# A change to a kernel

A Trainium2 kernel in raw Bass. Each change is traced through the code before it is run; then its result is given, and at the end why.

## The inputs

From the reference program:

~~~python
kernel_name = 'mk_gnn_ffn_d2_gnn_r32_6ed72a'
~~~

The reference program's inputs, by name, type and shape:

~~~text
x: float32 [3125, 256]
src: int32 [50000]
dst: int32 [50000]
edge_attr_3: float32 [50000, 3]
edge_type_64: int32 [50000]
L0_gnn_query_emb: float32 [256]
L0_gnn_Wq: float32 [256, 256]
L0_gnn_bq: float32 [256]
L0_gnn_Wk: float32 [256, 256]
L0_gnn_bk: float32 [256]
L0_gnn_Wv: float32 [256, 256]
L0_gnn_bv: float32 [256]
L0_gnn_rel_w: float32 [64, 64]
L0_gnn_Wo: float32 [256, 256]
L0_gnn_bo: float32 [256]
L0_gnn_gamma: float32 [256]
L0_gnn_beta: float32 [256]
L0_ffn_attention_mask: float32 [8, 1, 1, 128]
L0_ffn_wr: float32 [256, 1]
L0_ffn_br: float32 [1]
L0_ffn_w1: float32 [256, 1024]
L0_ffn_b1: float32 [1024]
L0_ffn_w2: float32 [1024, 256]
L0_ffn_b2: float32 [256]
L1_gnn_lin_src_w0: float32 [64, 64]
L1_gnn_lin_src_w1: float32 [64, 64]
L1_gnn_lin_dst_w0: float32 [64, 64]
L1_gnn_lin_dst_w1: float32 [64, 64]
L1_gnn_tp1_w00: float32 [64, 64]
L1_gnn_tp1_w11: float32 [64, 64]
L1_gnn_tp1_w01: float32 [64, 64]
L1_gnn_tp1_w10: float32 [64, 64]
L1_gnn_tp2_w00: float32 [64, 64]
L1_gnn_tp2_w11: float32 [64, 64]
L1_gnn_tp2_w01: float32 [64, 64]
L1_gnn_tp2_w10: float32 [64, 64]
L1_gnn_lin_hidden_w0: float32 [64, 64]
L1_gnn_lin_hidden_w1: float32 [64, 64]
L1_gnn_lin_scalar_w: float32 [64, 64]
L1_ffn_Wr: float32 [256, 8]
L1_ffn_W1s: float32 [256, 1024]
L1_ffn_b1s: float32 [1024]
L1_ffn_W2s: float32 [1024, 256]
L1_ffn_b2s: float32 [256]
L1_ffn_W1p: float32 [8, 256, 1024]
L1_ffn_b1p: float32 [8, 1024]
L1_ffn_W2p: float32 [8, 1024, 256]
L1_ffn_b2p: float32 [8, 256]
~~~

## The kernel

This version passes the check below. Parts that the changes do not touch are left out, as marked.

~~~python
from contextlib import ExitStack
import numpy as np
import concourse.bass as bass
from concourse import mybir
ALU = mybir.AluOpType
ACT = mybir.ActivationFunctionType
F32 = mybir.dt.float32
BF16 = mybir.dt.bfloat16
I32 = mybir.dt.int32
U32 = mybir.dt.uint32
AX = mybir.AxisListType
ds = bass.ds
N = 3125
E = 50000
D = 256
P = 125
NT = N // P
# ... lines 18 to 21 left out
EP = 128
U = 4
CH = U * P
SORT_STEPS = E // CH
T = -(-((E + NT * (EP - 1)) // EP) // (2 * U)) * 2 * U
STEPS = T // U
# ... lines 28 to 44 left out
        self.nc, self.ctx = nc, ctx
# ... lines 46 to 52 left out
class Chain:
    def __init__(self, eng, sem):
        self.eng, self.sem, self.n = eng, sem, 0
    def __call__(self, ins):
        self.n += 1
        ins.then_inc(self.sem, 1)
# ... lines 59 to 89 left out
def build_sort(nc, m, a):
    with ExitStack() as ctx:
# ... lines 92 to 103 left out
        with ExitStack() as c1:
            def sb1(name, shape, dt=F32):
                return c1.enter_context(nc.sbuf_tensor(name, shape, dt))
# ... lines 107 to 113 left out
            ps = [c1.enter_context(nc.psum_tensor(f"ps_f{i}", [P, 512], F32)) for i in range(8)]
# ... lines 115 to 181 left out
        with ExitStack() as c1:
            sem1 = Sems(nc, c1)
            ps_hist = c1.enter_context(nc.psum_tensor("ps_hist", [P, 512], F32))
            ps_sum = c1.enter_context(nc.psum_tensor("ps_sum", [P, 512], F32))
            ps_pre = c1.enter_context(nc.psum_tensor("ps_pre", [P, 512], F32))
# ... lines 187 to 195 left out
            s_ch = sem1("s_pre_ch")
            s_sum = sem1("s_sum")
            block = c1.enter_context(nc.Block())
            @block.vector
            def _(dve):
                def hot(step, b):
                    dve.tensor_tensor(lo_hot[b][:, :, :], m.iota[0:P, None, 0:P].to_broadcast([P, U, P]),
                                      lo[:, ds(step * U, U), None].to_broadcast([P, U, P]), ALU.is_equal
                                      ).then_inc(s_made, 1)
                hot(0, 0)
                hot(1, 1)
                with dve.Fori(1, SORT_STEPS // 2) as it:
                    for b in range(2):
                        dve.wait_ge(s_used, 2 * it + b - 1)
                        hot(2 * it + b, b)
                ch = Chain(dve, s_ch)
                dve.wait_ge(s_hist, 1)
                ch(dve.tensor_copy(hist[:, :], ps_hist[:, 0:NT]))
                dve.wait_ge(s_sum, 1)
# ... lines 215 to 225 left out
                ch(dve.tensor_reduce(of_tile[:, :], passed[:, :, :], AX.X, ALU.add))
                ch(dve.tensor_scalar(of_tile[:, :], of_tile[:, :], float(NT - 1), None, ALU.min))
                ch(dve.tensor_copy(m.node_tile[0:1, 0:T], of_tile[:, :]))
            @block.tensor
            def _(pe):
                def count(step, b, start_, stop_):
                    for u in range(U):
                        last = pe.matmul(ps_hist[:, 0:NT], lo_hot[b][:, u, :], hi_hot[:, step * U + u, :],
# ... lines 234 to 238 left out
                count(0, 0, True, False)
                pe.wait_ge(s_made, 2)
                count(1, 1, False, False)
                with pe.Fori(1, SORT_STEPS // 2) as it:
                    for b in range(2):
                        pe.wait_ge(s_made, 2 * it + b + 1)
                        count(2 * it + b, b, False, False)
                pe.wait_ge(s_used, SORT_STEPS)
                pe.sem_inc(s_hist, 1)
                pe.wait_ge(s_ch, 1)
                pe.matmul(ps_sum[:, 0:NT], m.ones[0:P, 0:P], hist[:, :], start=True, stop=True)
                pe.matmul(ps_pre[:, 0:NT], m.after[0:P, 0:P], hist[:, :], start=True, stop=True).then_inc(s_sum, 1)
        with ExitStack() as c1:
            sem1 = Sems(nc, c1)
            def sb1(name, shape, dt=F32):
                return c1.enter_context(nc.sbuf_tensor(name, shape, dt))
# ... lines 255 to 263 left out
            ps_dst = [c1.enter_context(nc.psum_tensor(f"ps_dst{b}", [P, 512], F32)) for b in range(2)]
            ps_lo = [c1.enter_context(nc.psum_tensor(f"ps_lo{b}", [P, 512], F32)) for b in range(2)]
            ps_base = [c1.enter_context(nc.psum_tensor(f"ps_base{b}", [P, 512], F32)) for b in range(2)]
            ps_cnt = [c1.enter_context(nc.psum_tensor(f"ps_cnt{b}", [P, 512], F32)) for b in range(2)]
# ... lines 268 to 282 left out
            def _(sp):
                sp.sem_inc(s_rows, 2)
# ... lines 285 to 290 left out
            def _(pe):
                def spread(s, it, b):
                    pe.wait_ge(s_rowl[b], 16 * it + 16)
                    if not (known(s) and s < 2):
# ... lines 295 to 317 left out
            def _(dve):
# ... lines 319 to 324 left out
                dve.sem_inc(s_run, 1)
                dve.sem_inc(s_place, 1)
                dve.wait_ge(s_mask, 5)
                def prepare(s, b):
                    dve.wait_ge(s_rows, s + 3)
                    if not (known(s) and s < 1):
# ... lines 331 to 343 left out
                def settle(s, it, b):
# ... lines 345 to 349 left out
                    dve.tensor_reduce(base[b][:, :], picked[b][:, :, :], AX.X, ALU.add).then_inc(s_base, 1)
                    dve.wait_ge(s_base, s + 1)
                    dve.wait_ge(s_rank, s + 1)
                    if not (known(it) and it < 1):
# ... lines 354 to 367 left out
            def _(act):
                def pack(s, it, b):
                    if not known(it):
# ... lines 371 to 378 left out
            def _(pool):
                with pool.Fori(0, SORT_STEPS // 2) as it:
                    for b in range(2):
                        s = 2 * it + b
                        pool.wait_ge(s_place, s + 2)
                        pool.sem_inc(s_go, 1)
                        pool.wait_ge(s_recs, s + 1)
                        pool.sem_inc(s_go, 1)
# ... lines 387 to 393 left out
def build_reload(nc, m):
    with ExitStack() as ctx:
        sem = Sems(nc, ctx)
        s_rec = [sem(f"s_recl{i}") for i in range(4)]
        s_ch = sem("s_vec")
# ... lines 399 to 409 left out
        def _(act):
            for i in range(1, 4, 2):
                act.dma_start(m.rec[:, cut[i]:cut[i + 1], :], view[:, cut[i]:cut[i + 1], :]).then_inc(s_rec[i], 16)
            act.wait_ge(s_ch, 3)
            act.activation(n2[:, :], n2[:, :], ACT.Sqrt).then_inc(s_sq, 1)
        @block.vector
        def _(dve):
            for i in range(4):
                dve.wait_ge(s_rec[i], 16)
            ch = Chain(dve, s_ch)
# ... lines 420 to 422 left out
            ch(dve.tensor_reduce(n2[:, :], sq[:, :, :], AX.X, ALU.add))
            dve.wait_ge(s_sq, 1)
            ch(dve.tensor_scalar(n2[:, :], n2[:, :], 1e-12, None, ALU.add))
            ch(dve.reciprocal(n2[:, :], n2[:, :]))
            ch(dve.tensor_tensor(m.unit[:, :, :], vec, n2[:, :, None].to_broadcast([EP, TX, 3]), ALU.mult))
            ch(dve.tensor_tensor(sq[:, :, :], m.unit[:, :, :], m.unit[:, :, :], ALU.mult))
            ch(dve.tensor_reduce(m.unit2[:, :], sq[:, :, :], AX.X, ALU.add))
@stage
def layer_norm(nc, m, tag, x, y, gamma=None, beta=None):
    with ExitStack() as ctx:
# ... lines 433 to 438 left out
        s_ch = sem(f"s_ch_{tag}")
        block = ctx.enter_context(nc.Block())
        @block.vector
        def _(dve):
# ... lines 443 to 446 left out
            ch = Chain(dve, s_ch)
# ... lines 448 to 455 left out
            ch(dve.reciprocal(rs[:, :], rs[:, :]))
# ... lines 457 to 462 left out
        def _(act):
            act.wait_ge(s_ch, 5)
            act.activation(rs[:, :], rs[:, :], ACT.Sqrt).then_inc(s_sq, 1)
@stage
def add_all(nc, tag, pairs):
    with ExitStack() as ctx:
        s_ch = Sems(nc, ctx)(f"s_add_{tag}")
        block = ctx.enter_context(nc.Block())
        @block.vector
        def _(dve):
            ch = Chain(dve, s_ch)
# ... lines 474 to 476 left out
def project(nc, m, tag, prepare, weights, width, finish, keep=None, halves=2, own=0):
    NW = len(weights)
    with ExitStack() as ctx:
# ... lines 480 to 482 left out
        ps_t = ctx.enter_context(nc.psum_tensor(f"ps_t_{tag}", [128, 6, 256], F32))
        ps_o = ctx.enter_context(nc.psum_tensor(f"ps_o_{tag}", [128, 6, 256], F32))
# ... lines 485 to 492 left out
        def _(dve):
            dve.sem_inc(s_tr, 1)
            with dve.Fori(0, NG) as g:
                count = [0]
                def ch(ins):
                    count[0] += 1
                    ins.then_inc(s_own, 1)
                    dve.wait_ge(s_own, g * own + count[0])
                dve.wait_ge(s_tr, g + 1)
                prepare(dve, g, rows, ch).then_inc(s_prep, 1)
                for c in range(NW):
                    dve.wait_ge(s_mm, NW * g + c + 1)
                    finish(dve, g, c, ps_o[0:P, 0:G, 0:width], ch).then_inc(s_fin, 1)
                assert count[0] == own
        @block.tensor
        def _(pe):
            pe.sem_inc(s_evac, 1)
            pe.sem_inc(s_fin, 1)
            with pe.Fori(0, NG) as g:
# ... lines 512 to 519 left out
                for c, w in enumerate(weights):
                    pe.wait_ge(s_fin, NW * g + c + 1)
                    for u in range(G):
                        for k in range(halves):
                            last = pe.matmul(ps_o[0:P, u, 0:width], rows_t[:, u, k, :], w[:, k, :],
# ... lines 525 to 536 left out
def known(s):
    return isinstance(s, int)
@stage
def build_scores(nc, m):
    with ExitStack() as ctx:
# ... lines 542 to 544 left out
        R = 4
        idx = [sb(f"a_idx{r}", [EP, U], U32) for r in range(R)]
        k_rows = [m.spare[:, r * U * D:(r + 1) * U * D].rearrange("p (u d) -> p u d", u=U) for r in range(R)]
        hot = [sb(f"a_hot{b}", [EP, U, P], BF16) for b in range(2)]
# ... lines 549 to 553 left out
        ps_q = [ctx.enter_context(nc.psum_tensor(f"a_psq{b}", [EP, U, D], F32)) for b in range(2)]
        ps_t = [ctx.enter_context(nc.psum_tensor(f"a_pst{b}", [128, 2, U, EP], BF16)) for b in range(2)]
        ps_r = [ctx.enter_context(nc.psum_tensor(f"a_psr{b}", [EP, 2 * U, HD], F32)) for b in range(2)]
# ... lines 557 to 564 left out
        s_prod = sem("a_prod")
        s_sum = sem("a_sum")
        block = ctx.enter_context(nc.Block())
        @block.gpsimd
        def _(pool):
            def gather(s, r):
                pool.wait_ge(s_idx, s + 1)
                pool.sem_inc(s_go, 1)
                if not (known(s) and s < R):
                    pool.wait_ge(s_kmod, s - R + 1)
                    pool.sem_inc(s_go, 1)
# ... lines 576 to 581 left out
            with pool.Fori(1, STEPS // R) as it:
# ... lines 583 to 585 left out
        def _(act):
            def index(s, r):
                act.activation(idx[r][:, :], m.src[:, ds(s * U, U)], ACT.Copy).then_inc(s_idx, 1)
            def turned(s, b):
                act.wait_ge(s_tr, s + 1)
                if not (known(s) and s < 2):
# ... lines 592 to 598 left out
            with act.Fori(1, STEPS // R) as it:
# ... lines 600 to 604 left out
        def _(pe):
            def turn(s, b):
                pe.wait_ge(s_hot, s + 1)
                if not (known(s) and s < 2):
                    pe.wait_ge(s_ev, s - 1)
                for u in range(U):
                    pe.transpose(ps_t[b][0:P, 0, u, :], hot[b][:, u, :], m.ident_b[:, :])
                    last = pe.transpose(ps_t[b][0:NREL, 1, u, :], rel_hot[b][:, u, :], m.ident_b[:, :])
                last.then_inc(s_tr, 1)
            def expand(s, b):
                pe.wait_ge(s_ev, s + 1)
                if not (known(s) and s < 2):
                    pe.wait_ge(s_prod, s - 1)
                for u in range(U):
                    j = pe.value_load(m.node_tile[0:1, ds(s * U + u, 1)], min_val=0, max_val=NT - 1)
# ... lines 620 to 625 left out
            with pe.Fori(0, (STEPS - 2) // 2) as it:
# ... lines 627 to 629 left out
            expand(STEPS - 1, 1)
        @block.vector
        def _(dve):
            def make(s, b):
                if not (known(s) and s < 2):
                    dve.wait_ge(s_tr, s - 1)
                dve.tensor_tensor(hot[b][:, :, :], m.iota[:, None, 0:P].to_broadcast([EP, U, P]),
# ... lines 637 to 640 left out
            def score(s, it, r):
# ... lines 642 to 644 left out
                dve.wait_ge(s_sum, s + 1)
# ... lines 646 to 649 left out
                dve.tensor_tensor(prod[b][:, :, :], kmod[b][:, :, :], ps_q[b][:, :, :], ALU.mult).then_inc(s_prod, 1)
                dve.wait_ge(s_prod, s + 1)
                dve.tensor_reduce(m.s[:, ds(s * U, U), :].rearrange("p u h -> p (u h)"),
                                  prod[b].rearrange("p u (h d) -> p (u h) d", h=H), AX.X, ALU.add).then_inc(s_sum, 1)
            dve.sem_inc(s_sum, 1)
            make(0, 0)
            make(1, 1)
            with dve.Fori(0, STEPS // R - 1) as it:
# ... lines 658 to 660 left out
            for r in range(R):
                if r < R - 2:
                    make(STEPS - R + r + 2, r % 2)
                score(STEPS - R + r, STEPS // R - 1, r)
@stage
def build_weights(nc, m):
    with ExitStack() as ctx:
# ... lines 668 to 679 left out
        spare = m.agg[0:1, :, :].rearrange("p j c -> p (j c)")
        er = spare[:, 0:4 * W].rearrange("p (c w) -> p c w", c=4)
        link = sb("x_link", [1, W + H])
        both = spare[:, 4 * W:6 * W].rearrange("p (c w) -> p c w", c=2)
# ... lines 684 to 688 left out
        NBK = -(-W // 512)
        ps_a = ctx.enter_context(nc.psum_tensor("x_psa", [128, NBK * 512], F32))
        ps_b = ctx.enter_context(nc.psum_tensor("x_psb", [128, NBK * 512], F32))
        s_ch = sem("x_ch")
# ... lines 693 to 698 left out
        def _(dve):
            ch = Chain(dve, s_ch)
# ... lines 701 to 704 left out
            ch(dve.tensor_copy(st[:, :], ps_a[:, 0:W]))
# ... lines 706 to 719 left out
            ch(dve.tensor_copy(ends_t[:, :], ps_a[0:4 * NBLK, 0:128]))
# ... lines 721 to 738 left out
            ch(dve.tensor_copy(cc.rearrange("p c b -> p (c b)"), ps_a[:, 0:2 * NBLK]))
# ... lines 740 to 751 left out
        def _(pe):
            flat = m.s[:, 0:T, :].rearrange("p t h -> p (t h)")
            dflat = dst4.rearrange("p t h -> p (t h)")
            pe.wait_ge(s_ch, marks["dst4"])
            for b in range(NBLK):
                c = slice(b * 128, (b + 1) * 128)
                pe.transpose(ps_a[:, c], flat[:, c], m.ident[:, :])
                last = pe.transpose(ps_b[:, c], dflat[:, c], m.ident[:, :])
            last.then_inc(s_pe, 1)
            pe.wait_ge(s_ch, marks["ends"])
            pe.transpose(ps_a[0:4 * NBLK, 0:128], ends.rearrange("p c b -> p (c b)"), m.ident[:, :]).then_inc(s_pe, 1)
            pe.wait_ge(s_d[3], 16)
            pe.transpose(ps_a[:, 0:2 * NBLK], carry_t[:, :], m.ident[0:2 * NBLK, 0:2 * NBLK]).then_inc(s_pe, 1)
            pe.wait_ge(s_ch, marks["max"])
# ... lines 766 to 770 left out
        def _(sp):
            sp.wait_ge(s_ch, marks["ends_t"])
# ... lines 773 to 775 left out
            sp.wait_ge(s_ch, marks["carry"])
# ... lines 777 to 780 left out
        def _(act):
            act.wait_ge(s_ch, marks["sub"])
            act.activation(m.s[:, 0:T, :], m.s[:, 0:T, :], ACT.Exp).then_inc(s_fin, 1)
@stage
def build_values(nc, m):
    WD = D + H
    with ExitStack() as ctx:
# ... lines 788 to 790 left out
        R = 4
        idx = [sb(f"b_idx{r}", [EP, U], U32) for r in range(R)]
        v_rows = [sb(f"b_v{r}", [EP, U, D]) for r in range(R)]
        hot = [sb(f"b_hot{b}", [EP, U, P]) for b in range(2)]
        msg = [sb(f"b_msg{b}", [EP, U, WD]) for b in range(2)]
        ps = [ctx.enter_context(nc.psum_tensor(f"b_ps{i}", [P, 512], F32)) for i in range(2 * U)]
# ... lines 797 to 799 left out
        s_msg = sem("b_msg")
# ... lines 801 to 805 left out
        def _(pool):
            def gather(s, r):
                pool.wait_ge(s_idx, s + 1)
                pool.sem_inc(s_go, 1)
                if not (known(s) and s < R):
                    pool.wait_ge(s_msg, s - R + 1)
                    pool.sem_inc(s_go, 1)
# ... lines 813 to 818 left out
            with pool.Fori(1, STEPS // R) as it:
# ... lines 820 to 822 left out
        def _(act):
# ... lines 824 to 827 left out
            with act.Fori(1, STEPS // R) as it:
                for r in range(R):
                    act.wait_ge(s_msg, R * it + r - R + 1)
                    index(R * it + r, r)
        @block.tensor
        def _(pe):
            def body(s, b):
                pe.wait_ge(s_msg, s + 1)
                if not (known(s) and s < 2):
                    pe.wait_ge(s_add, s - 1)
                for u in range(U):
                    last = pe.matmul(ps[b * U + u][:, 0:WD], hot[b][:, u, :], msg[b][:, u, :], start=True, stop=True)
# ... lines 840 to 842 left out
            with pe.Fori(1, STEPS // 2) as it:
# ... lines 844 to 846 left out
        def _(dve):
            def make(s, it, r):
                b = r % 2
                if not (known(s) and s < 2):
                    dve.wait_ge(s_mm, s - 1)
                dve.tensor_tensor(hot[b][:, :, :], m.iota[:, None, 0:P].to_broadcast([EP, U, P]),
                                  m.rec[:, ds(s * U, U), R_LO:R_LO + 1].to_broadcast([EP, U, P]), ALU.is_equal)
                dve.tensor_copy(msg[b][:, :, D:WD], m.s[:, ds(s * U, U), :])
                dve.wait_ge(s_v[r], 16 * U * it + 16 * U)
                dve.tensor_tensor(msg[b][:, :, 0:D].rearrange("p u (h d) -> p u h d", h=H),
                                  v_rows[r].rearrange("p u (h d) -> p u h d", h=H),
                                  m.s[:, ds(s * U, U), :, None].to_broadcast([EP, U, H, HD]), ALU.mult
                                  ).then_inc(s_msg, 1)
            def add(s, b):
                dve.wait_ge(s_mm, s + 1)
                for u in range(U):
                    j = dve.value_load(m.node_tile[0:1, ds(s * U + u, 1)], min_val=0, max_val=NT - 1)
                    if not (known(s) and s == 0 and u == 0):
                        dve.wait_ge(s_zero, s * U + u + 1)
                    last = dve.tensor_tensor(m.agg[:, j, 0:WD], m.agg[:, j, 0:WD], ps[b * U + u][:, 0:WD], ALU.add)
                    last.then_inc(s_zero, 1)
                dve.wait_ge(s_zero, s * U + U + 1)
                dve.sem_inc(s_add, 1)
            dve.memset(m.agg[:, :, :], 0.0).then_inc(s_zero, 1)
            make(0, 0, 0)
            dve.wait_ge(s_zero, 1)
            for r in range(1, R):
                make(r, 0, r)
                add(r - 1, (r - 1) % 2)
            with dve.Fori(1, STEPS // R) as it:
                for r in range(R):
                    make(R * it + r, it, r)
                    add(R * it + r - 1, (r - 1) % 2)
            add(STEPS - 1, 1)
# ... lines 881 to 887 stand in the diff
        def sb(name, shape, dt=F32):
            return ctx.enter_context(nc.sbuf_tensor(name, shape, dt))
        idx = [sb(f"g_idx{r}", [EP, U], U32) for r in range(R)]
        rows = [sb(f"g_rows{r}", [EP, U, 64 + D]) for r in range(R)]
        xr = sb("g_xr", [EP, U, 64, 3])
        ut = [sb(f"g_ut{b}", [128, U, EP]) for b in range(2)]
        lk = [sb(f"g_lk{b}", [64, U, EP]) for b in range(2)]
        mx = sb("g_mx", [EP, U])
        nm = sb("g_nm", [EP, U])
        ex = sb("g_ex", [EP, U, 64])
        z = sb("g_z", [EP, U])
        en = sb("g_en", [EP, U])
        rz = sb("g_rz", [EP, U])
        al = sb("g_al", [EP, U])
        ar = sb("g_ar", [EP, U, 3])
        t1 = sb("g_t1", [EP, U, 64])
        o = [sb(f"g_o{b}", [EP, U, 192]) for b in range(2)]
        hot = [sb(f"g_hot{b}", [EP, U, P]) for b in range(2)]
# ... lines 906 to 914 stand in the diff
        s_xr = sem("g_xr")
        s_y = sem("g_y")
        s_tr = sem("g_tr")
        s_ut = sem("g_ut")
        s_h = sem("g_h")
        s_lk = sem("g_lk")
        s_out = sem("g_out")
        s_o = sem("g_o")
        s_nm = sem("g_nm")
        s_ex = sem("g_ex")
        s_al = sem("g_al")
        s_xm = sem("g_xm")
        s_hot = sem("g_hot")
        s_msg = sem("g_msg")
        s_prod = sem("g_prod")
        s_sum = sem("g_sum")
        s_ch = sem("g_ch")
        block = ctx.enter_context(nc.Block())
        @block.gpsimd
        def _(pool):
            def gather(s, r):
                pool.wait_ge(s_idx, s + 1)
                pool.sem_inc(s_go, 1)
                if not (known(s) and s < R):
                    pool.wait_ge(s_xm, s - R + 1)
                    pool.sem_inc(s_go, 1)
# ... lines 941 to 946 left out
            with pool.Fori(1, STEPS // R) as it:
                for r in range(R):
                    gather(R * it + r, r)
            for r in range(3):
                gather(STEPS + r, r)
            for r in range(3):
                pool.wait_ge(s_x[r], 16 * U * (STEPS // R + 1))
        @block.scalar
        def _(act):
            def index(s, r):
                act.activation(idx[r][:, :], m.src[:, ds(s * U, U)], ACT.Copy).then_inc(s_idx, 1)
            def turned(s, b):
                act.wait_ge(s_tr, s + 1)
                act.activation(ut[b][:, :, :], ps_t[:, :, :], ACT.Copy).then_inc(s_ut, 1)
            def relu(s, b):
                act.wait_ge(s_h, s + 1)
                act.activation(lk[b][:, :, :], ps_h[:, :, :], ACT.Relu).then_inc(s_lk, 1)
            def take(s, b):
                act.wait_ge(s_out, s + 1)
                act.activation(o[b][:, :, :], ps_o[:, :, 0:192], ACT.Copy).then_inc(s_o, 1)
            def exps(s, b):
# ... lines 968 to 974 stand in the diff
                index(s, s)
            turned(0, 0)
            relu(0, 0)
            take(0, 0)
            turned(1, 1)
            relu(1, 1)
            exps(0, 0)
            with act.Fori(0, STEPS // R) as it:
                for r in range(R):
                    s, b = R * it + r, r % 2
                    turned(s + 2, b)
                    act.wait_ge(s_al, s + 1)
                    act.wait_ge(s_prod, s * U + U)
                    for u in range(U):
                        last = act.activation(msg[b][:, u, 64:256], rows[r][:, u, 128:320], ACT.Copy,
                                              scale=al[:, u:u + 1])
# ... lines 991 to 994 left out
                    act.wait_ge(s_x[r], 16 * U * it + 16 * U)
                    index(s + R, r)
        @block.tensor
        def _(pe):
            def turn(s, r):
                pe.wait_ge(s_y, s + 2)
                for u in range(U):
                    last = pe.transpose(ps_t[:, u, :], rows[r][:, u, 0:128], m.ident[:, :])
                last.then_inc(s_tr, 1)
            def hidden(s, b):
                pe.wait_ge(s_ut, s + 1)
                pe.matmul(ps_h.rearrange("p u e -> p (u e)"), m.w_h[:, :],
# ... lines 1007 to 1019 stand in the diff
            hidden(0, 0)
            out(0, 0)
            turn(1, 1)
            hidden(1, 1)
            with pe.Fori(0, STEPS // R) as it:
                for r in range(R):
# ... lines 1026 to 1039 stand in the diff
                dve.wait_ge(s_x[r], 16 * U * it + 16 * U)
                dve.wait_ge(s_y, s + 1)
                dve.tensor_tensor(xr[:, :, :, :], rows[r][:, :, 128:320].rearrange("p u (c k) -> p u c k", k=3),
                                  m.unit[:, ds(s * U, U), None, :].to_broadcast([EP, U, 64, 3]), ALU.mult
                                  ).then_inc(s_xr, 1)
# ... lines 1045 to 1103 stand in the diff
    ctp = float(1.0 / np.sqrt(128.0))
    kap = c8 * ctp * c8
    sq3 = float(np.sqrt(3.0))
    names = ["lin_src_w0", "lin_src_w1", "tp1_w00", "tp1_w11", "tp1_w01", "tp1_w10", "tp2_w00", "tp2_w11",
             "tp2_w01", "tp2_w10", "lin_hidden_w0", "lin_hidden_w1"]
    with ExitStack() as ctx:
        sem = Sems(nc, ctx)
        w = ctx.enter_context(nc.sbuf_tensor("gw_w", [64, 12, 64], F32))
        wt = ctx.enter_context(nc.sbuf_tensor("gw_wt", [64, 6, 64], F32))
        pr = ctx.enter_context(nc.sbuf_tensor("gw_pr", [64, 4, 64], F32))
        abt = ctx.enter_context(nc.sbuf_tensor("gw_abt", [64, 4, 64], F32))
        ab = ctx.enter_context(nc.sbuf_tensor("gw_ab", [64, 2, 64], F32))
        up = ctx.enter_context(nc.sbuf_tensor("gw_up", [64, 5, 64], F32))
        ps = [ctx.enter_context(nc.psum_tensor(f"gw_ps{i}", [64, 8, 64], F32)) for i in range(3)]
# ... lines 1118 to 1125 left out
        def _(sp):
# ... lines 1127 to 1132 left out
            sp.dma_start(m.w_l[64:128, :], up[:, 4, :]).then_inc(s_mv, 16)
            sp.wait_ge(s_mv, 64)
        @block.tensor
        def _(pe):
# ... lines 1137 to 1158 left out
            for k in range(2):
                last = pe.matmul(ps[1][:, 6 + k, :], abt[:, k, :], m.w_s[:, :], start=True, stop=True)
            last.then_inc(s_tr, 1)
        @block.vector
        def _(dve):
# ... lines 1164 to 1178 left out
            dve.tensor_scalar(m.w_s[:, :], m.w_s[:, :], 0.99, None, ALU.mult)
# ... lines 1180 to 1184 left out
            dve.tensor_scalar(m.w_l[0:64, :], ps[1][:, 7, :], 0.01, None, ALU.mult)
# ... lines 1186 to 1188 left out
def feed_forward(nc, m, tag, act_func, first, rest, gate):
    n_rest = 0 if rest is None else rest[0].shape[0]
    with ExitStack() as ctx:
# ... lines 1192 to 1200 left out
        ps_h = [ctx.enter_context(nc.psum_tensor(f"ps_h{b}_{tag}", [128, 1024], F32)) for b in range(2)]
        ps_y = ctx.enter_context(nc.psum_tensor(f"ps_y_{tag}", [128, 6, 256], F32))
# ... lines 1203 to 1207 left out
        s_ch = sem(f"s_ch_{tag}")
# ... lines 1209 to 1243 left out
        def _(pe):
            pe.sem_inc(s_g, 2)
# ... lines 1246 to 1266 left out
        def _(act):
            act.sem_inc(s_y, 1)
            def body(e, it, b, g):
# ... lines 1270 to 1272 left out
                for c in range(NF):
                    act.wait_ge(s_h, n * NF + c + 1)
                    for i in range(2):
                        last = act.activation(hs[:, c, SPLIT[i]:SPLIT[i + 1]],
                                              ps_h[c % 2][:, 512 * i:512 * i + SPLIT[i + 1] - SPLIT[i]],
                                              act_func, bias=b1[b][:, c:c + 1])
# ... lines 1279 to 1281 left out
        def _(dve):
            dve.sem_inc(s_t, 1)
            def body(e, it, b, g):
# ... lines 1285 to 1291 left out
                if f is not None:
                    dve.tensor_tensor(t[:, :, :], t[:, :, :], f.to_broadcast([P, G, D]), ALU.mult).then_inc(s_ch, 1)
                else:
                    dve.sem_inc(s_ch, 1)
                dve.wait_ge(s_ch, 2 * n + 1)
                x = m.x[:, ds(g * G, G), :]
                dve.tensor_tensor(x, x, t[:, :, :], ALU.add).then_inc(s_ch, 1)
                dve.wait_ge(s_ch, 2 * n + 2)
            with dve.Fori(0, NG) as g:
                body(0, 0, 0, g)
            dve.sem_inc(s_exp, 1)
            if rest is not None:
                with dve.Fori(0, n_rest // 2) as it:
                    with dve.Fori(0, NG) as g:
                        body(2 * it + 1, it, 1, g)
                    dve.sem_inc(s_exp, 1)
                    with dve.Fori(0, NG) as g:
                        body(2 * it + 2, it + 1, 0, g)
                    dve.sem_inc(s_exp, 1)
@stage
def build_top(nc, m):
    with ExitStack() as ctx:
        sem = Sems(nc, ctx)
        ps = ctx.enter_context(nc.psum_tensor("t_ps", [NT, 512], F32))
# ... lines 1316 to 1325 left out
        s_ch = sem("t_ch")
# ... lines 1327 to 1337 left out
        def _(dve):
# ... lines 1339 to 1359 left out
            ch = Chain(dve, s_ch)
            ch(dve.tensor_reduce(rank[:, :], part[:, :, :], AX.X, ALU.add))
# ... lines 1362 to 1364 left out
def build_router(nc, m):
    with ExitStack() as ctx:
# ... lines 1367 to 1369 left out
        mx = sb("mx", [P, NT])
# ... lines 1371 to 1383 left out
        ps = ctx.enter_context(nc.psum_tensor("r_ps", [P, 2, 512], F32))
        s_ch = sem("r_ch")
        s_ex = sem("r_ex")
# ... lines 1387 to 1391 left out
        def _(act):
            act.wait_ge(s_ch, 2)
            act.activation(p[:, :, :], m.mask[:, :, :], ACT.Exp).then_inc(s_ex, 1)
        @block.vector
        def _(dve):
            ch = Chain(dve, s_ch)
            ch(dve.tensor_reduce(mx[:, :], m.mask[:, :, :], AX.X, ALU.max))
            ch(dve.tensor_tensor(m.mask[:, :, :], m.mask[:, :, :], mx[:, :, None].to_broadcast(shape), ALU.subtract))
            dve.wait_ge(s_ex, 1)
            ch(dve.tensor_reduce(sm[:, :], p[:, :, :], AX.X, ALU.add))
            ch(dve.reciprocal(sm[:, :], sm[:, :]))
            ch(dve.tensor_tensor(p[:, :, :], p[:, :, :], sm[:, :, None].to_broadcast(shape), ALU.mult))
            for e in range(NE):
# ... lines 1405 to 1409 left out
                ch(dve.tensor_reduce(rank[:, :, e], cmp_[:, :, :], AX.X, ALU.add))
# ... lines 1411 to 1413 left out
            ch(dve.tensor_reduce(sm[:, :], p[:, :, :], AX.X, ALU.add))
            ch(dve.reciprocal(sm[:, :], sm[:, :]))
# ... lines 1416 to 1418 left out
            for e in range(NE):
                dve.tensor_tensor_scan(upto[:, :, e], m.ones[0:P, 0:NT], tot[:, :, e], 0.0, ALU.mult, ALU.add
                                       ).then_inc(s_ch, 1)
                ch.n += 1
            dve.wait_ge(s_ch, ch.n)
# ... lines 1424 to 1434 left out
            for k in range(TOP):
                ch(dve.tensor_scalar(sel[:, :, :], rank[:, :, :], float(k), None, ALU.is_equal))
                ch(dve.tensor_tensor(cmp_[:, :, :], sel[:, :, :], p[:, :, :], ALU.mult))
                ch(dve.tensor_reduce(m.gate[:, :, k], cmp_[:, :, :], AX.X, ALU.add))
                ch(dve.tensor_tensor(cmp_[:, :, :], sel[:, :, :], place[:, :, :], ALU.mult))
                ch(dve.tensor_reduce(sm[:, :], cmp_[:, :, :], AX.X, ALU.add))
# ... lines 1441 to 1443 left out
            ch(dve.tensor_reduce(of_tile[:, :], passed[:, :, :], AX.X, ALU.add))
            ch(dve.tensor_scalar(of_tile[:, :], of_tile[:, :], float(NE - 1), None, ALU.min))
            ch(dve.tensor_copy(m.expert[:, :], of_tile[:, :]))
            ch(dve.tensor_scalar(mx[:, :], m.iota[0:P, 0:NT], float(P), m.part[0:P, 0:1], ALU.mult, ALU.add))
            ch(dve.tensor_copy(m.number[:, :], mx[:, :]))
        @block.tensor
        def _(pe):
            flat = sel.rearrange("p j e -> p (j e)")
            pe.wait_ge(s_ch, marks["sel"])
# ... lines 1453 to 1455 left out
def send_rows(nc, m):
    with ExitStack() as ctx:
# ... lines 1458 to 1478 left out
        def _(pool):
            pool.wait_ge(s_fill, 16)
            with pool.Fori(0, NG) as g:
                pool.wait_ge(s_slot, g + 1)
                pool.sem_inc(s_go, 1)
# ... lines 1484 to 1500 left out
def build_experts(nc, m, a):
    with ExitStack() as ctx:
# ... lines 1503 to 1515 left out
        ps_x = ctx.enter_context(nc.psum_tensor("e_psx", [128, 4, EP], F32))
        ps_h = ctx.enter_context(nc.psum_tensor("e_psh", [EP, FF], F32))
        ps_t = ctx.enter_context(nc.psum_tensor("e_pst", [128, NF, EP], F32))
        ps_y = [ctx.enter_context(nc.psum_tensor(f"e_psy{b}", [EP, 512], F32)) for b in range(2)]
# ... lines 1520 to 1533 left out
        s_out = [sem(f"e_out{b}") for b in range(2)]
        block = ctx.enter_context(nc.Block())
        @block.sync
        def _(sp):
# ... lines 1538 to 1542 left out
            def store(t, b):
                sp.wait_ge(s_ys, t + 1)
                sp.dma_start(m.y_d[ds(t * EP, EP), :], y[b][:, :]).then_inc(s_out[b], 16)
# ... lines 1546 to 1548 left out
            for b in range(2):
                sp.wait_ge(s_out[b], 16 * ET // 2)
        @block.gpsimd
        def _(pool):
            def gather(t, r):
                pool.wait_ge(s_idx, t + 1)
                pool.sem_inc(s_go, 1)
                if not (known(t) and t < ER):
                    pool.wait_ge(s_tr, t - ER + 1)
                    pool.sem_inc(s_go, 1)
# ... lines 1559 to 1571 left out
        def _(pe):
            def turn(t, it, r):
                pe.wait_ge(s_x[r], 16 * it + 16)
                if not (known(t) and t < 1):
# ... lines 1576 to 1579 left out
            def layer1(t, b):
                e = pe.value_load(m.expert[0:1, ds(t, 1)], min_val=0, max_val=NE - 1)
                pe.wait_ge(s_xt, t + 1)
                if not (known(t) and t < 1):
# ... lines 1584 to 1594 left out
            def layer2(t, b):
                e = pe.value_load(m.expert[0:1, ds(t, 1)], min_val=0, max_val=NE - 1)
# ... lines 1597 to 1614 left out
        def _(act):
# ... lines 1616 to 1620 left out
            def gelu(t):
                e = act.value_load(m.expert[0:1, ds(t, 1)], min_val=0, max_val=NE - 1)
                act.wait_ge(s_ht, t + 1)
                for c in range(NF):
                    last = act.activation(ht[:, c, :], ps_t[:, c, :], ACT.Gelu, bias=b1[:, e, c:c + 1])
# ... lines 1626 to 1646 left out
        def _(dve):
            def first(t):
                dve.wait_ge(s_h, t + 1)
                if not (known(t) and t < 1):
# ... lines 1651 to 1655 left out
            def second(t, it, b):
                e = dve.value_load(m.expert[0:1, ds(t, 1)], min_val=0, max_val=NE - 1)
                dve.wait_ge(s_y, t + 1)
                if not known(it):
                    dve.wait_ge(s_out[b], 16 * it)
# ... lines 1661 to 1669 left out
def combine_experts(nc, m):
    with ExitStack() as ctx:
# ... lines 1672 to 1691 left out
        def _(pool):
            def gather(g):
                pool.wait_ge(s_slot, TOP * g + TOP)
                pool.sem_inc(s_go, 1)
                if not known(g):
                    pool.wait_ge(s_done, g)
                    pool.sem_inc(s_go, 1)
# ... lines 1699 to 1707 left out
        def _(dve):
            with dve.Fori(0, NG) as g:
# ... lines 1710 to 1718 left out
                dve.sem_inc(s_done, 1)
# ... lines 1720 to 1738 left out
def build(nc, a, out):
    m = Memory()
    with ExitStack() as top:
        def sb(name, shape, dt=F32, to=top):
            return to.enter_context(nc.sbuf_tensor(name, shape, dt))
# ... lines 1744 to 1758 left out
        m.before = sb("before", [128, 128])
        m.after = sb("after", [128, 128])
# ... lines 1761 to 1764 left out
        m.node_tile = sb("node_tile", [1, T], I32, to=edges)
        m.h = sb("h", [P, NT, D], to=edges)
        agg_full = sb("agg", [128, NT, 448], to=edges)
        m.agg = agg_full[0:P, :, :]
# ... lines 1769 to 1771 left out
        m.unit = sb("unit", [EP, TX, 3], to=edges)
        m.unit2 = sb("unit2", [EP, TX], to=edges)
# ... lines 1774 to 1779 left out
        with ExitStack() as l0:
# ... lines 1781 to 1787 left out
            with ExitStack() as c1:
                qe = sb("qe", [P, D], to=c1)
                bias = [sb(f"bias{i}", [P, D], to=c1) for i in range(3)]
                wqkv = [sb(f"wqkv{i}", [128, 2, D], to=c1) for i in range(3)]
                move(nc, "qkv", [(qe[:, :], vec(a["L0_gnn_query_emb"]))]
                     + [(bias[i][:, :], vec(a["L0_gnn_b" + c])) for i, c in enumerate("qkv")]
                     + [(wqkv[i][:, :, :], half(a["L0_gnn_W" + c])) for i, c in enumerate("qkv")])
                scale_qkv(nc, m, qe, bias[0])
# ... lines 1796 to 1798 left out
                def take(dve, g, c, ps, ch):
                    b = bias[c][:, None, :].to_broadcast([P, G, D])
                    if c == 0:
                        return dve.scalar_tensor_tensor(m.q[:, ds(g * G, G), :], ps, 0.125, b, ALU.mult, ALU.add)
                    to = m.agg[:, ds(g * G, G), 0:D] if c == 1 else m.v[:, ds(g * G, G), :]
                    return dve.tensor_tensor(to, ps, b, ALU.add)
                project(nc, m, "qkv", enhance, wqkv, D, take)
            move(nc, "kv", [(rows(m.k_d), m.agg[:, :, 0:D]), (rows(m.v_d), m.v[:, :, :])])
# ... lines 1807 to 1811 left out
            with ExitStack() as c1:
# ... lines 1813 to 1820 left out
                def normalise(dve, g, slot, ch):
                    gs = ds(g * G, G)
                    shape = [P, G, H, HD]
                    ch(dve.tensor_tensor(hd(slot[:, :, :]), hd(m.agg[:, gs, 0:D]),
# ... lines 1825 to 1859 left out
        with ExitStack() as c0:
# ... lines 1861 to 1863 left out
            m.w_s = sb("w_s", [64, 64], to=c0)
            m.w_l = sb("w_l", [128, 64], to=c0)
            move(nc, "h", [(rows(m.h_d), m.h[:, :, :]), (m.w_s[:, :], a["L1_gnn_lin_scalar_w"])])
# ... lines 1867 to 1869 left out
            with ExitStack() as c1:
                tmp = sb("tmp1", [P, G, D], to=c1)
                def vectors(dve, g, slot, ch):
                    ch(dve.memset(slot[:, :, 192:256], 0.0))
                    return dve.tensor_copy(slot[:, :, 0:192].rearrange("p u (k c) -> p u k c", k=3),
                                           m.agg[:, ds(g * G, G), 64:256].rearrange("p u (c k) -> p u k c", k=3))
# ... lines 1876 to 1964 left out
~~~

## The check

Each version is built for the chip and then run in the instruction-level simulator with its race detector on. The run must end, and the outputs must be finite and agree with the reference within bounds. A version can fail by a data race, a semaphore race, a deadlock, NaN or inf, wrong values, a read of memory that it has not written, or a refusal by the build. The simulator fills memory that was never written with NaN and refuses most reads of bytes that still belong to an earlier tile.

## Change 1, to the kernel above

~~~diff
--- before.py
+++ after.py
@@ -881,7 +881,7 @@
 @stage
 def build_geometric(nc, m):
     MW = 64 + 192 + 192
-    OWN = 8
+    OWN = 6
     R = 8
     with ExitStack() as ctx:
         sem = Sems(nc, ctx)
@@ -906,9 +906,8 @@
         msg = [sb(f"g_msg{b}", [EP, U, MW]) for b in range(2)]
         ps_t = ctx.enter_context(nc.psum_tensor("g_pst", [128, U, EP], F32))
         ps_h = ctx.enter_context(nc.psum_tensor("g_psh", [64, U, EP], F32))
-        ps_s = [ctx.enter_context(nc.psum_tensor(f"g_pss{b}", [EP, 2 * U, 64], F32)) for b in range(2)]
         ps_o = ctx.enter_context(nc.psum_tensor("g_pso", [EP, U, 256], F32))
-        ps_a = [ctx.enter_context(nc.psum_tensor(f"g_psa{i}", [P, 512], F32)) for i in range(2)]
+        ps_a = [ctx.enter_context(nc.psum_tensor(f"g_psa{u}", [P, 512], F32)) for u in range(U)]
         s_idx = sem("g_idx")
         s_x = [sem(f"g_x_{r}") for r in range(R)]
         s_go = sem("g_go")
@@ -968,7 +967,7 @@
                 act.wait_ge(s_nm, s + 1)
                 act.activation(en[:, :], nm[:, :], ACT.Exp)
                 for u in range(U):
-                    last = act.activation(ex[:, u, :], ps_s[b][:, u, :], ACT.Exp, bias=nm[:, u:u + 1],
+                    last = act.activation(ex[:, u, :], ps_o[:, u, 192:256], ACT.Exp, bias=nm[:, u:u + 1],
                                           accum_out=z[:, u:u + 1])
                 last.then_inc(s_ex, 1)
             for s in range(R):
@@ -1007,13 +1006,13 @@
                           ut[b].rearrange("p u e -> p (u e)"), start=True, stop=True).then_inc(s_h, 1)
             def out(s, b):
                 if not known(s):
-                    pe.wait_ge(s_o, s)
+                    pe.wait_ge(s_ex, s)
                 for u in range(U):
                     pe.matmul(ps_o[:, u, 0:192], ut[b][:, u, :], m.w_o[:, :], start=True, stop=True)
                 pe.wait_ge(s_lk, s + 1)
                 for u in range(U):
-                    pe.matmul(ps_s[b][:, u, :], ut[b][:, u, :], m.w_l[:, :], start=True, stop=False)
-                    last = pe.matmul(ps_s[b][:, u, :], lk[b][:, u, :], m.w_s[:, :], start=False, stop=True)
+                    pe.matmul(ps_o[:, u, 192:256], ut[b][:, u, :], m.w_l[:, :], start=True, stop=False)
+                    last = pe.matmul(ps_o[:, u, 192:256], lk[b][:, u, :], m.w_s[:, :], start=False, stop=True)
                 last.then_inc(s_out, 1)
             pe.sem_inc(s_prod, 2 * U)
             turn(0, 0)
@@ -1026,14 +1025,14 @@
                     s, b = R * it + r, r % 2
                     turn(s + 2, (r + 2) % R)
                     out(s + 1, 1 - b)
+                    hidden(s + 2, b)
                     pe.wait_ge(s_hot, s + 1)
                     pe.wait_ge(s_xm, s + 1)
                     pe.wait_ge(s_msg, s + 1)
                     for u in range(U):
                         pe.wait_ge(s_sum, s * U + u + 1)
-                        pe.matmul(ps_a[u % 2][:, 0:MW], hot[b][:, u, :], msg[b][:, u, :], start=True, stop=True
+                        pe.matmul(ps_a[u][:, 0:MW], hot[b][:, u, :], msg[b][:, u, :], start=True, stop=True
                                   ).then_inc(s_prod, 1)
-                    hidden(s + 2, b)
         @block.vector
         def _(dve):
             def lead(s, it, r):
@@ -1045,59 +1044,69 @@
                 dve.wait_ge(s_xr, s + 1)
                 dve.tensor_reduce(rows[r][:, :, 0:64], xr[:, :, :, :], AX.X, ALU.add).then_inc(s_y, 1)
             def largest(s, b, ch):
-                dve.wait_ge(s_out, s + 1)
-                ch(dve.tensor_reduce(mx[:, :], ps_s[b][:, 0:U, :], AX.X, ALU.max))
+                dve.wait_ge(s_o, s + 1)
+                ch(dve.tensor_reduce(mx[:, :], ps_o[:, :, 192:256], AX.X, ALU.max))
                 dve.tensor_scalar(nm[:, :], mx[:, :], 0.0, -1.0, ALU.max, ALU.mult).then_inc(s_nm, 1)
             def one_hot(s, b):
                 dve.tensor_tensor(hot[b][:, :, :], m.iota[:, None, 0:P].to_broadcast([EP, U, P]),
                                   m.rec[:, ds(s * U, U), R_LO:R_LO + 1].to_broadcast([EP, U, P]), ALU.is_equal
                                   ).then_inc(s_hot, 1)
-            dve.memset(m.agg[:, :, :], 0.0).then_inc(s_sum, 2)
+            dve.memset(m.agg[:, :, :], 0.0).then_inc(s_sum, U)
             dve.sem_inc(s_y, 1)
             for s in range(3):
                 lead(s, 0, s)
             first = Chain(dve, s_ch)
             largest(0, 0, first)
             one_hot(0, 0)
-            with dve.Fori(0, STEPS // R) as it:
+            def messages(s, b, ch):
+                dve.wait_ge(s_ex, s + 1)
+                ch(dve.scalar_tensor_tensor(rz[:, :], en[:, :], 192.0, z[:, :], ALU.mult, ALU.add))
+                ch(dve.reciprocal(rz[:, :], rz[:, :]))
+                dve.tensor_tensor(al[:, :], en[:, :], rz[:, :], ALU.mult).then_inc(s_al, 1)
+                dve.wait_ge(s_o, s + 1)
+                ch(dve.tensor_tensor(t1[:, :, :], o[b][:, :, 128:192],
+                                     m.unit2[:, ds(s * U, U), None].to_broadcast([EP, U, 64]), ALU.mult))
+                dve.wait_ge(s_al, s + 1)
+                dve.tensor_tensor(ar[:, :, :], m.unit[:, ds(s * U, U), :],
+                                  al[:, :, None].to_broadcast([EP, U, 3]), ALU.mult)
+                ch(dve.tensor_tensor(t1[:, :, :], t1[:, :, :], o[b][:, :, 0:64], ALU.add))
+                ch(dve.tensor_tensor(t1[:, :, :], t1[:, :, :], rz[:, :, None].to_broadcast([EP, U, 64]), ALU.mult))
+                dve.wait_ge(s_prod, s * U + U)
+                dve.tensor_tensor(msg[b][:, :, 0:64], t1[:, :, :], ex[:, :, :], ALU.mult)
+                for u in range(U):
+                    last = dve.tensor_tensor(msg[b][:, u, 256:448].rearrange("p (k c) -> p k c", k=3),
+                                             o[b][:, u, None, 64:128].to_broadcast([EP, 3, 64]),
+                                             ar[:, u, :, None].to_broadcast([EP, 3, 64]), ALU.mult)
+                last.then_inc(s_msg, 1)
+                dve.wait_ge(s_msg, s + 1)
+            def additions(s):
+                for u in range(U):
+                    j = dve.value_load(m.node_tile[0:1, ds(s * U + u, 1)], min_val=0, max_val=NT - 1)
+                    dve.wait_ge(s_prod, s * U + u + 1 + 2 * U)
+                    dve.wait_ge(s_sum, s * U + u + U)
+                    dve.tensor_tensor(m.agg[:, j, 0:MW], m.agg[:, j, 0:MW], ps_a[u][:, 0:MW], ALU.add
+                                      ).then_inc(s_sum, 1)
+            def step(s, it, r):
+                b = r % 2
+                count = [0]
+                def ch(ins):
+                    count[0] += 1
+                    ins.then_inc(s_ch, 1)
+                    dve.wait_ge(s_ch, s * OWN + count[0] + 1)
+                messages(s, b, ch)
+                largest(s + 1, 1 - b, ch)
+                assert count[0] == OWN
+                if not (known(s) and s == 0):
+                    additions(s - 1)
+                dve.wait_ge(s_prod, s * U + 2 * U)
+                one_hot(s + 1, 1 - b)
+                lead(s + 3, it if r < R - 3 else it + 1, (r + 3) % R)
+            for r in range(R):
+                step(r, 0, r)
+            with dve.Fori(1, STEPS // R) as it:
                 for r in range(R):
-                    s, b = R * it + r, r % 2
-                    count = [0]
-                    def ch(ins):
-                        count[0] += 1
-                        ins.then_inc(s_ch, 1)
-                        dve.wait_ge(s_ch, s * OWN + count[0] + 1)
-                    dve.wait_ge(s_ex, s + 1)
-                    ch(dve.scalar_tensor_tensor(rz[:, :], en[:, :], 192.0, z[:, :], ALU.mult, ALU.add))
-                    ch(dve.reciprocal(rz[:, :], rz[:, :]))
-                    dve.tensor_tensor(al[:, :], en[:, :], rz[:, :], ALU.mult).then_inc(s_al, 1)
-                    dve.wait_ge(s_o, s + 1)
-                    ch(dve.tensor_tensor(t1[:, :, :], o[b][:, :, 128:192],
-                                         m.unit2[:, ds(s * U, U), None].to_broadcast([EP, U, 64]), ALU.mult))
-                    dve.wait_ge(s_al, s + 1)
-                    dve.tensor_tensor(ar[:, :, :], m.unit[:, ds(s * U, U), :],
-                                      al[:, :, None].to_broadcast([EP, U, 3]), ALU.mult)
-                    ch(dve.tensor_tensor(t1[:, :, :], t1[:, :, :], o[b][:, :, 0:64], ALU.add))
-                    ch(dve.tensor_tensor(t1[:, :, :], t1[:, :, :], rz[:, :, None].to_broadcast([EP, U, 64]), ALU.mult))
-                    dve.wait_ge(s_prod, s * U + U)
-                    ch(dve.tensor_tensor(msg[b][:, :, 0:64], t1[:, :, :], ex[:, :, :], ALU.mult))
-                    for u in range(U):
-                        last = dve.tensor_tensor(msg[b][:, u, 256:448].rearrange("p (k c) -> p k c", k=3),
-                                                 o[b][:, u, None, 64:128].to_broadcast([EP, 3, 64]),
-                                                 ar[:, u, :, None].to_broadcast([EP, 3, 64]), ALU.mult)
-                    ch(last)
-                    dve.sem_inc(s_msg, 1)
-                    largest(s + 1, 1 - b, ch)
-                    assert count[0] == OWN
-                    lead(s + 3, it if r < R - 3 else it + 1, (r + 3) % R)
-                    dve.wait_ge(s_prod, s * U + 2 * U)
-                    one_hot(s + 1, 1 - b)
-                    for u in range(U):
-                        j = dve.value_load(m.node_tile[0:1, ds(s * U + u, 1)], min_val=0, max_val=NT - 1)
-                        dve.wait_ge(s_prod, s * U + u + 1 + 2 * U)
-                        dve.wait_ge(s_sum, s * U + u + 2)
-                        dve.tensor_tensor(m.agg[:, j, 0:MW], m.agg[:, j, 0:MW], ps_a[u % 2][:, 0:MW], ALU.add
-                                          ).then_inc(s_sum, 1)
+                    step(R * it + r, it, r)
+            additions(STEPS - 1)
 @stage
 def build_geometric_weights(nc, m, a):
     c8 = 1.0 / 8.0
~~~

### Trace

1. Hunks, in order.
- `OWN` goes from 8 to 6.
- `ps_s` is removed; `ps_a` grows from 2 tiles to U = 4.
- `exps` reads `ps_o[:, u, 192:256]`.
- `out` waits on `s_ex >= s` instead of `s_o >= s`; the logit matmuls write `ps_o[:, u, 192:256]`.
- `hidden(s + 2, b)` moves ahead of the scatter matmuls, which write `ps_a[u]`.
- `largest` waits on `s_o` and reads `ps_o`; the memset adds U to `s_sum`; the DVE body splits into `messages`, `additions` (one step late) and `step`; trip 0 is peeled; `one_hot` precedes `lead`; `s_msg` rides on the last tensor_tensor.

2. Constants. (50000 + 25·127)//128 = 415, rounded up to a multiple of 8: T = 416, STEPS = 104, R = 8, 13 trips. PSUM banks: `ps_t` 1, `ps_h` 1, `ps_o` 4·256·4 B = 2, `ps_a` 4; total 8 of 8, as before (1+1+2+2+2). MW = 448 fits 512 columns. Matmul with PSUM output, ACT and DVE reads of PSUM, and one PSUM input per tensor_tensor are all legal.

3. `s_ch` count. `messages` calls `ch` five times (rz twice, t1 three times), `largest` once: 6 = OWN. `first` contributes 1, matching the `+ 1`. In the peeled steps s is an int, and step 8 continues at 8·6 + 1 + 1 = 50. Consistent.

4. Accumulation in `ps_o`. Bank 0 holds u = 0, 1, bank 1 holds u = 2, 3. The four `0:192` matmuls are single groups. Per u, `start=True` then `start=False` onto the same columns follow with nothing between. The Trainium skill, "PSUM — Partial Sum Buffer", states that the first flag clears bits and not data, so the `0:192` results survive. Values hold.

5. Do readers of `ps_o` collide by bank? `take(s)` waits `s_out >= s + 1`, raised by the last matmul; the Trainium skill, "TensorE: Matmul & The Clock Gate", states that matmuls finish in program order. `largest(s)` waits `s_o >= s + 1`, so the DVE read follows `take`. `exps(s)` waits `s_nm >= s + 1`, raised by the `tensor_scalar` after the `ch` on the reduce. `out(s + 1)` waits `s_ex >= s + 1`. The chain out, take, largest, exps, out is fully serial. In the loop `out(1, 1)` has s = R·it + 1, not an int, so it waits `s_ex >= 1`. Closed by `pe.wait_ge(s_ex, s)`.

6. Does the new wait close a cycle? PE trip s: turn(s+2), out(s+1), hidden(s+2), scatter(s). ACT trip s: turned(s+2), wait `s_al >= s + 1`, msg copies, then lines 991 to 994, which are left out; they carry the remaining `take`, `relu`, `exps` calls and the `s_xm` increment, in an order not printed. out(s+1) needs exps(s): exps(0) is in the prologue. hidden(s+2) needs `s_ut >= s + 3` from turned(s+2), first in ACT trip s, which needs only turn(s+2). turn(s+2) waits `s_y >= s + 4`, i.e. lead(s+2), at the end of DVE step s−1. That step needs `s_o >= s + 1` (take(s)), additions(s−2), and `s_prod >= 4(s−1) + 8`, which with the seed of 8 means scatter(s−2) finished. All belong to earlier PE trips. DVE step s needs take(s+1) ← out(s+1) in PE trip s, and scatter(s) needs `s_msg >= s + 1`, raised in `messages` before `largest(s+1)`. Moving hidden(s+2) earlier only feeds relu(s+2) sooner. lead(s+3) needs gather(s+3), gated by `s_xm >= s − 4`. No cycle on the printed lines.

7. `ps_h` with `hidden` moved: is relu(s+1) finished before hidden(s+2) writes? out(s+1), directly before it, holds `pe.wait_ge(s_lk, s + 1)` with its argument s+1, i.e. `s_lk >= s + 2`. That is relu(s+1). Ordered. `ut[b]`: turned(s+2) waits on `s_tr`, raised by turn(s+2), behind out(s) and hidden(s) on PE. `ps_t`: turn(s+2) now still follows hidden(s+1), whose wait `s_ut >= s + 2` covers turned(s+1). `lk[b]`: relu(s+2) waits for hidden(s+2), behind out(s).

8. `ps_a` reuse. Number the scatter matmuls and adds n = 4s + u; `s_sum` = 4 + adds done. PE waits `s_sum >= n + 1`, so n − 3 adds are done: adds 0 to n−4, and add n−4 is the last reader of `ps_a[u]`. n = 0..3 need only the memset (4). n = 4 needs 5: add 0. n = 415 needs 416: add 411. Each add waits `s_prod >= n + 9`, matmul n done, and `s_sum >= n + 4`, the previous add done, which orders repeated `m.agg[:, j]` updates. additions(s−1) run in step s and unlock scatter(s); they need only scatter(s−1). `additions(STEPS - 1)` supplies adds 412..415, so all 416 run. Both semaphores have a single incrementing engine.

9. `hot` and `msg`. one_hot(s+1) writes `hot[1 - b]` after `s_prod >= 4s + 8`, scatter(s−1) done, the last reader. `msg[b]` writes wait `s_prod >= 4s + 4`, scatter(s−2). Unchanged and sufficient; one_hot(104) and lead(106) existed before.

10. Removed waits. The `msg[b][:, :, 0:64]` product lost its `ch`. Its readers and overwriters: scatter(s) via `s_msg`; exps(s+1) overwriting `ex`, `en`, `z` via `s_nm`; the next `t1` write. All follow `last.then_inc(s_msg, 1)` and `dve.wait_ge(s_msg, s + 1)`, so the question is whether the increment of a later DVE instruction covers it. The Trainium skill, "PSUM — Partial Sum Buffer", states that the Vector queue is strict FIFO and an engine-attached increment fires on completion; the increment sits three or more instructions later, and the following ones write columns 256:448, disjoint from 0:64, and read neither. `ar` is written before two `ch` waits ahead of its readers. `nm`: largest(s+1) writes after `s_ex >= s + 1` in `messages`. `mx`: rewritten after `s_ex`, which follows `s_nm`.

11. `s_msg` semaphore: one increment per step, waited for by PE and DVE at s + 1; no skip is possible. The dropped `s_o >= s` in `out` is implied, since exps(s−1) ← `s_nm` ← `s_o >= s`. `o[b]`: take(s+2) ← out(s+2) ← exps(s+1) ← largest(s+1), which follows the `s_msg` wait after every `o[b]` read of step s. `xr` in `lead` is guarded by `s_y >= s + 1`; `al` is rewritten only after exps(s+1), whose place relative to the ACT copies lies in the omitted lines and is unchanged.

12. Last trip, s = 103: out(104) waits `s_ex >= 104`, largest(104) waits `s_o >= 105`; the earlier code had out(104) raising `s_out`, and whether take(104) runs rests on lines 991 to 994, where the prologue pattern has `take` one step ahead of the messages. `exps` reads bank columns that out(s) has written under the name `ps_o`.

13. Weighing. No certain fault was found. The riskiest new accesses are the three-engine sharing of the `ps_o` banks, closed by `dve.wait_ge(s_o, s + 1)` and `pe.wait_ge(s_ex, s)`, and `ps_a[u]` reuse, closed by `pe.wait_ge(s_sum, s * U + u + 1)`. The remaining doubt is the order in the omitted ACT lines. The forecast is a pass.

Verdict before the run: it passes the check (chance of passing: 80 in 100).

### Result

The version passed the check.

## Why change 1 passed

A near version failed with a data race:

~~~text
PsumBankConflict: PSUM bank conflict (core 0): Activation READ(g_pso) and the earlier DVE READ(g_pso) both use PSUM bank 2, partitions 0-31, and nothing orders them: the earlier instruction is DVE instruction #2810 and engine Activation is only synchronized with DVE instructions through #2805.
Prior Instruction I-6115 : DVE TensorReduce wait:S[g_out]>=1 out=[dt.float32@g_mx_set:[[4, 128], [1, 4]]] in=[dt.float32@g_pso_set+192:[[1024, 128], [256, 4], [1, 64]]] op=AluOpType.max axis=AxisListType.X  update:S[g_ch]++1
[cut]
~~~

From that version to this one:

~~~diff
--- before.py
+++ after.py
@@ -1045,5 +1045,5 @@
                 dve.tensor_reduce(rows[r][:, :, 0:64], xr[:, :, :, :], AX.X, ALU.add).then_inc(s_y, 1)
             def largest(s, b, ch):
-                dve.wait_ge(s_out, s + 1)
+                dve.wait_ge(s_o, s + 1)
                 ch(dve.tensor_reduce(mx[:, :], ps_o[:, :, 192:256], AX.X, ALU.max))
                 dve.tensor_scalar(nm[:, :], mx[:, :], 0.0, -1.0, ALU.max, ALU.mult).then_inc(s_nm, 1)
~~~

The change moves the logits into `ps_o[:, u, 192:256]`, which lies in the same two banks that `take` reads as `ps_o[:, :, 0:192]`. The Trainium skill, "PSUM — Partial Sum Buffer", gives the deciding rule: two engines on one bank and quadrant at once collide, even read against read and on disjoint columns. The message applies the same rule.

The line that keeps this right is `dve.wait_ge(s_o, s + 1)` in `largest`: the DVE max starts only after `take` completes. `exps` then follows through `s_nm`, and the next `out` follows through `pe.wait_ge(s_ex, s)`.

The near version waits on `s_out` there. `take` waits on the same increment, so both engines are released together. The message shows I-6115, the TensorReduce into `g_mx` from `g_pso` at offset 192 with `wait:S[g_out]>=1`, unordered against an Activation read in bank 2. The Activation instruction is cut from the message. It is likely `take(0, 0)`, since `exps` is ordered behind the reduce by `s_nm`.

The kernel before the change also waited on `s_out`, but its reduce read `ps_s[b]`, which had banks of its own. The simulator pass settles nothing about the chip (not run).

The trace in hindsight. The forecast was right. Step 5 decided it: it chained out, take, largest, exps, out over the `ps_o` banks and named `dve.wait_ge(s_o, s + 1)`, the one line the failing near version lacks. Steps 6, 11 and 12 rested on left-out ACT lines: the order of `take`, `relu`, `exps` and the `s_xm` increment, the rewrite of `al`, and whether take(104) runs. The pass settles these for the simulator: no cycle closed, and `s_o` reached the 105 that largest(104) waits for. It also shows that the detector accepted step 10's cover of the `msg[b][:, :, 0:64]` write by the later `s_msg` increment.

To carry over. When a change folds one PSUM tile into spare columns of another, list every engine that reads or writes those banks. Check that a semaphore orders each pair, reader against reader included, because two readers waiting on the same producer increment are not ordered with each other.
